# Reworked per-tile schedule of the local-attention layer (load ahead of the q/k turn, q/k transposes moved to the psY banks, V evacuation as its own event), with the high part of the probability split moved from VectorE to ScalarE

A Trainium2 kernel in raw Bass, reviewed for correctness before it was run.

## The reference

~~~python
import numpy as np
import jax
import jax.numpy as jnp
def _softmax(x, axis=-1):
    return jax.nn.softmax(x, axis=axis)
def _gelu(x):
    return jax.nn.gelu(x, approximate=True)
def _silu(x):
    return jax.nn.silu(x)
def _sigmoid(x):
    return jax.nn.sigmoid(x)
def _layernorm(x, axis=-1, eps=1e-05):
    m = jnp.mean(x, axis=axis, keepdims=True)
    v = jnp.var(x, axis=axis, keepdims=True)
    return (x - m) / jnp.sqrt(v + eps)
def _scatter_add(tgt, idx, src, axis=0):
    return tgt.at[idx].add(src)
def _segment_sum(src, seg, n):
    return jax.ops.segment_sum(src, seg, n)
kernel_name = 'mk_recurrent_d1_jaxref_r8_784f33'
def setup_inputs(seed: int=0):
    np.random.seed(seed)
    _w = jnp.asarray
    def _L0_attn_setup():
        import jax, jax.numpy as jnp
        import numpy as np
        import math
        EPS_LN = 1e-05
        SCALE = 16.0
        def layer_norm(x, g):
            mean = jnp.mean(x, axis=-1, keepdims=True)
            var = jnp.var(x, axis=-1, keepdims=True)
            return (x - mean) * jax.lax.rsqrt(var + EPS_LN) * g
        def l2norm(t):
            n = jnp.linalg.norm(t, axis=-1, keepdims=True)
            return t / jnp.maximum(n, 1e-12)
        key = jax.random.key(seed)
        ks = jax.random.split(key, 4)
        b, n, dim, h, dh = (4, 256, 128, 8, 64)
        inner = h * dh
        x = jax.random.normal(ks[0], (b, n, dim), dtype=jnp.float32)
        Wq = jax.random.normal(ks[1], (dim, inner), dtype=jnp.float32) * dim ** (-0.5)
        Wkv = jax.random.normal(ks[2], (dim, 2 * dh), dtype=jnp.float32) * dim ** (-0.5)
        Wout = jax.random.normal(ks[3], (inner, dim), dtype=jnp.float32) * inner ** (-0.5)
        norm_g = jnp.ones((dim,), dtype=jnp.float32)
        out_norm_g = jnp.ones((dim,), dtype=jnp.float32)
        return {'x': x, 'norm_g': norm_g, 'Wq': Wq, 'Wkv': Wkv, 'Wout': Wout, 'out_norm_g': out_norm_g}
    _L0_attn_in = _L0_attn_setup()
    def _L0_ffn_setup():
        import jax, jax.numpy as jnp
        import numpy as np
        DIM = 128
        DEPTH = 2
        HEADS = 8
        DIM_HEAD = 64
        WINDOW = 64
        INNER = HEADS * DIM_HEAD
        HID = int(DIM * 4 * 2 / 3)
        B, N = (2, 1024)
        QK_SCALE = 8.0
        def shift_token(t):
            t1, t2 = jnp.split(t, 2, axis=-1)
            t2 = jnp.pad(t2, ((0, 0), (1, 0), (0, 0)))[:, :-1]
            return jnp.concatenate([t1, t2], axis=-1)
        def l2norm(t):
            return t / jnp.clip(jnp.linalg.norm(t, axis=-1, keepdims=True), 1e-12)
        def rotate_half(x):
            x1, x2 = jnp.split(x, 2, axis=-1)
            return jnp.concatenate([-x2, x1], axis=-1)
        def rotary_xpos(q, k):
            n = q.shape[-2]
            half_idx = jnp.arange(0, DIM_HEAD, 2, dtype=jnp.float32)
            inv_freq = 1.0 / 10000.0 ** (half_idx / DIM_HEAD)
            t = jnp.arange(n, dtype=jnp.float32)
            freqs = t[:, None] * inv_freq[None, :]
            freqs = jnp.concatenate([freqs, freqs], axis=-1)
            base = (half_idx + 0.4 * DIM_HEAD) / (1.4 * DIM_HEAD)
            power = (t - n // 2) / float(WINDOW // 2)
            scale = base[None, :] ** power[:, None]
            scale = jnp.concatenate([scale, scale], axis=-1)
            cos, sin = (jnp.cos(freqs), jnp.sin(freqs))
            q = q * cos * scale + rotate_half(q) * sin * scale
            k = k * cos / scale + rotate_half(k) * sin / scale
            return (q, k)
        def local_attention(q, k, v):
            b, h, n, d = q.shape
            w = n // WINDOW
            bq = q.reshape(b, h, w, WINDOW, d) * QK_SCALE
            bk = k.reshape(b, h, w, WINDOW, d)
            bv = v.reshape(b, h, w, WINDOW, d)
            def look_around(t):
                p = jnp.pad(t, ((0, 0), (0, 0), (1, 0), (0, 0), (0, 0)))
                return jnp.concatenate([p[:, :, :w], p[:, :, 1:]], axis=3)
            bk, bv = (look_around(bk), look_around(bv))
            bt = jnp.arange(n).reshape(w, WINDOW)
            btp = jnp.pad(bt, ((1, 0), (0, 0)), constant_values=-1)
            btk = jnp.concatenate([btp[:w], btp[1:]], axis=1)
            sim = jnp.einsum('bhwid,bhwjd->bhwij', bq, bk)
            i = bt[:, :, None]
            j = btk[:, None, :]
            mask = (i < j) | (i > j + WINDOW) | (j == -1)
            sim = jnp.where(mask, -jnp.finfo(sim.dtype).max, sim)
            attn = jax.nn.softmax(sim, axis=-1)
            out = jnp.einsum('bhwij,bhwjd->bhwid', attn, bv)
            return out.reshape(b, h, n, d)
        def _layer(x, wqkv, qs, ksc, wo, lg, lb, w1, b1, w2, b2):
            b, n, _ = x.shape
            h = shift_token(x)
            qkv = h @ wqkv
            q, k, v = jnp.split(qkv, 3, axis=-1)
            to_heads = lambda t: t.reshape(b, n, HEADS, DIM_HEAD).transpose(0, 2, 1, 3)
            q, k, v = (to_heads(q), to_heads(k), to_heads(v))
            q = l2norm(q) * qs
            k = l2norm(k) * ksc
            q, k = rotary_xpos(q, k)
            o = local_attention(q, k, v)
            o = o.transpose(0, 2, 1, 3).reshape(b, n, INNER)
            x = x + o @ wo
            h = shift_token(x)
            mu = h.mean(-1, keepdims=True)
            var = h.var(-1, keepdims=True)
            h = (h - mu) / jnp.sqrt(var + 1e-05) * lg + lb
            h = h @ w1 + b1
            a, g = jnp.split(h, 2, axis=-1)
            h = a * jax.nn.gelu(g, approximate=False)
            x = x + h @ w2 + b2
            return x
        key = jax.random.key(seed)
        ks = jax.random.split(key, 6)
        return {'x': jax.random.normal(ks[0], (B, N, DIM), jnp.float32), 'wqkv': jax.random.normal(ks[1], (DEPTH, DIM, 3 * INNER), jnp.float32) * 0.02, 'q_scale': jnp.ones((DEPTH, DIM_HEAD), jnp.float32), 'k_scale': jnp.ones((DEPTH, DIM_HEAD), jnp.float32), 'wo': jax.random.normal(ks[2], (DEPTH, INNER, DIM), jnp.float32) * 0.02, 'ln_g': jnp.ones((DEPTH, DIM), jnp.float32), 'ln_b': jnp.zeros((DEPTH, DIM), jnp.float32), 'w1': jax.random.normal(ks[3], (DEPTH, DIM, 2 * HID), jnp.float32) * 0.02, 'b1': jnp.zeros((DEPTH, 2 * HID), jnp.float32), 'w2': jax.random.normal(ks[4], (DEPTH, HID, DIM), jnp.float32) * 0.02, 'b2': jnp.zeros((DEPTH, DIM), jnp.float32)}
    _L0_ffn_in = _L0_ffn_setup()
    _d = {'L0_attn_x': _L0_attn_in['x'], 'L0_attn_norm_g': _L0_attn_in['norm_g'], 'L0_attn_Wq': _L0_attn_in['Wq'], 'L0_attn_Wkv': _L0_attn_in['Wkv'], 'L0_attn_Wout': _L0_attn_in['Wout'], 'L0_attn_out_norm_g': _L0_attn_in['out_norm_g'], 'L0_ffn_wqkv': _L0_ffn_in['wqkv'], 'L0_ffn_q_scale': _L0_ffn_in['q_scale'], 'L0_ffn_k_scale': _L0_ffn_in['k_scale'], 'L0_ffn_wo': _L0_ffn_in['wo'], 'L0_ffn_ln_g': _L0_ffn_in['ln_g'], 'L0_ffn_ln_b': _L0_ffn_in['ln_b'], 'L0_ffn_w1': _L0_ffn_in['w1'], 'L0_ffn_b1': _L0_ffn_in['b1'], 'L0_ffn_w2': _L0_ffn_in['w2'], 'L0_ffn_b2': _L0_ffn_in['b2']}
    _x0 = _d['L0_attn_x']
    _d['L0_attn_x'] = jax.random.normal(jax.random.fold_in(jax.random.key(seed), 1), (2, 1024, 128), dtype=_x0.dtype)
    del _x0
    return _d
def reference(L0_attn_x, L0_attn_norm_g, L0_attn_Wq, L0_attn_Wkv, L0_attn_Wout, L0_attn_out_norm_g, L0_ffn_wqkv, L0_ffn_q_scale, L0_ffn_k_scale, L0_ffn_wo, L0_ffn_ln_g, L0_ffn_ln_b, L0_ffn_w1, L0_ffn_b1, L0_ffn_w2, L0_ffn_b2):
    def _L0_attn_ref(x, norm_g, Wq, Wkv, Wout, out_norm_g):
        import jax, jax.numpy as jnp
        import numpy as np
        import math
        EPS_LN = 1e-05
        SCALE = 16.0
        def layer_norm(x, g):
            mean = jnp.mean(x, axis=-1, keepdims=True)
            var = jnp.var(x, axis=-1, keepdims=True)
            return (x - mean) * jax.lax.rsqrt(var + EPS_LN) * g
        def l2norm(t):
            n = jnp.linalg.norm(t, axis=-1, keepdims=True)
            return t / jnp.maximum(n, 1e-12)
        b, n, dim = x.shape
        h = 8
        dh = Wkv.shape[-1] // 2
        xn = layer_norm(x, norm_g)
        q = xn @ Wq
        kv = xn @ Wkv
        k, v = (kv[..., :dh], kv[..., dh:])
        q = q.reshape(b, n, h, dh).transpose(0, 2, 1, 3)
        q = q * SCALE
        q = l2norm(q)
        k = l2norm(k)
        rs = math.sqrt(SCALE)
        q = q * rs
        k = k * rs
        sim = jnp.einsum('bhid,bjd->bhij', q, k)
        attn = jax.nn.softmax(sim.astype(jnp.float32), axis=-1).astype(sim.dtype)
        out = jnp.einsum('bhij,bjd->bhid', attn, v)
        out = out.transpose(0, 2, 1, 3).reshape(b, n, h * dh)
        out = out @ Wout
        return layer_norm(out, out_norm_g)
    def _L0_ffn_ref(x, wqkv, q_scale, k_scale, wo, ln_g, ln_b, w1, b1, w2, b2):
        import jax, jax.numpy as jnp
        import numpy as np
        DIM = 128
        DEPTH = 2
        HEADS = 8
        DIM_HEAD = 64
        WINDOW = 64
        INNER = HEADS * DIM_HEAD
        HID = int(DIM * 4 * 2 / 3)
        B, N = (2, 1024)
        QK_SCALE = 8.0
        def shift_token(t):
            t1, t2 = jnp.split(t, 2, axis=-1)
            t2 = jnp.pad(t2, ((0, 0), (1, 0), (0, 0)))[:, :-1]
            return jnp.concatenate([t1, t2], axis=-1)
        def l2norm(t):
            return t / jnp.clip(jnp.linalg.norm(t, axis=-1, keepdims=True), 1e-12)
        def rotate_half(x):
            x1, x2 = jnp.split(x, 2, axis=-1)
            return jnp.concatenate([-x2, x1], axis=-1)
        def rotary_xpos(q, k):
            n = q.shape[-2]
            half_idx = jnp.arange(0, DIM_HEAD, 2, dtype=jnp.float32)
            inv_freq = 1.0 / 10000.0 ** (half_idx / DIM_HEAD)
            t = jnp.arange(n, dtype=jnp.float32)
            freqs = t[:, None] * inv_freq[None, :]
            freqs = jnp.concatenate([freqs, freqs], axis=-1)
            base = (half_idx + 0.4 * DIM_HEAD) / (1.4 * DIM_HEAD)
            power = (t - n // 2) / float(WINDOW // 2)
            scale = base[None, :] ** power[:, None]
            scale = jnp.concatenate([scale, scale], axis=-1)
            cos, sin = (jnp.cos(freqs), jnp.sin(freqs))
            q = q * cos * scale + rotate_half(q) * sin * scale
            k = k * cos / scale + rotate_half(k) * sin / scale
            return (q, k)
        def local_attention(q, k, v):
            b, h, n, d = q.shape
            w = n // WINDOW
            bq = q.reshape(b, h, w, WINDOW, d) * QK_SCALE
            bk = k.reshape(b, h, w, WINDOW, d)
            bv = v.reshape(b, h, w, WINDOW, d)
            def look_around(t):
                p = jnp.pad(t, ((0, 0), (0, 0), (1, 0), (0, 0), (0, 0)))
                return jnp.concatenate([p[:, :, :w], p[:, :, 1:]], axis=3)
            bk, bv = (look_around(bk), look_around(bv))
            bt = jnp.arange(n).reshape(w, WINDOW)
            btp = jnp.pad(bt, ((1, 0), (0, 0)), constant_values=-1)
            btk = jnp.concatenate([btp[:w], btp[1:]], axis=1)
            sim = jnp.einsum('bhwid,bhwjd->bhwij', bq, bk)
            i = bt[:, :, None]
            j = btk[:, None, :]
            mask = (i < j) | (i > j + WINDOW) | (j == -1)
            sim = jnp.where(mask, -jnp.finfo(sim.dtype).max, sim)
            attn = jax.nn.softmax(sim, axis=-1)
            out = jnp.einsum('bhwij,bhwjd->bhwid', attn, bv)
            return out.reshape(b, h, n, d)
        def _layer(x, wqkv, qs, ksc, wo, lg, lb, w1, b1, w2, b2):
            b, n, _ = x.shape
            h = shift_token(x)
            qkv = h @ wqkv
            q, k, v = jnp.split(qkv, 3, axis=-1)
            to_heads = lambda t: t.reshape(b, n, HEADS, DIM_HEAD).transpose(0, 2, 1, 3)
            q, k, v = (to_heads(q), to_heads(k), to_heads(v))
            q = l2norm(q) * qs
            k = l2norm(k) * ksc
            q, k = rotary_xpos(q, k)
            o = local_attention(q, k, v)
            o = o.transpose(0, 2, 1, 3).reshape(b, n, INNER)
            x = x + o @ wo
            h = shift_token(x)
            mu = h.mean(-1, keepdims=True)
            var = h.var(-1, keepdims=True)
            h = (h - mu) / jnp.sqrt(var + 1e-05) * lg + lb
            h = h @ w1 + b1
            a, g = jnp.split(h, 2, axis=-1)
            h = a * jax.nn.gelu(g, approximate=False)
            x = x + h @ w2 + b2
            return x
        for l in range(DEPTH):
            x = _layer(x, wqkv[l], q_scale[l], k_scale[l], wo[l], ln_g[l], ln_b[l], w1[l], b1[l], w2[l], b2[l])
        return x
    x = L0_attn_x
    xn = _layernorm(x, axis=-1)
    s = _L0_attn_ref(xn, L0_attn_norm_g, L0_attn_Wq, L0_attn_Wkv, L0_attn_Wout, L0_attn_out_norm_g)
    g = _silu(_L0_ffn_ref(xn, L0_ffn_wqkv, L0_ffn_q_scale, L0_ffn_k_scale, L0_ffn_wo, L0_ffn_ln_g, L0_ffn_ln_b, L0_ffn_w1, L0_ffn_b1, L0_ffn_w2, L0_ffn_b2))
    x = x + s * g
    return x
_drawn_inputs = setup_inputs
def setup_inputs(seed=0):
    import zlib
    import numpy as np
    out = dict(_drawn_inputs(seed))
    spreads = {'L0_attn_norm_g': (1.0, 0.2),
     'L0_attn_out_norm_g': (1.0, 0.2),
     'L0_ffn_q_scale': (1.0, 0.6),
     'L0_ffn_k_scale': (1.0, 0.6),
     'L0_ffn_ln_g': (1.0, 0.6),
     'L0_ffn_ln_b': (0.0, 0.8),
     'L0_ffn_b1': (0.0, 0.8),
     'L0_ffn_b2': (0.0, 0.322)}
    factors = {'L0_ffn_wqkv': 3.616, 'L0_ffn_wo': 3.615, 'L0_ffn_w1': 5.562, 'L0_ffn_w2': 5.485}
    for name, (base, spread) in spreads.items():
        noise = np.random.default_rng([zlib.crc32(name.encode()), seed]).standard_normal(out[name].shape)
        drawn = base * np.exp(spread * noise) if base else spread * noise
        out[name] = jnp.asarray(drawn.astype(out[name].dtype))
    for name, factor in factors.items():
        out[name] = (out[name] * factor).astype(out[name].dtype)
    return out
~~~

## The kernel before

This version passed the check below.

Parts that the change does not touch are left out, as marked.

~~~python
import concourse.bass as bass
from concourse import mybir
from contextlib import ExitStack
import numpy as np
def gated_mqa_local_block(nc, x, norm_g, wq, wkv, wout, out_norm_g, wqkv, q_scale, k_scale, wo, ln_g, ln_b,
                          w1, b1, w2, b2, rope, ident_in, identh_in, shift_in, mask_in, keep_in, out):
    f32, f32r, f16, bf16 = mybir.dt.float32, mybir.dt.float32r, mybir.dt.float16, mybir.dt.bfloat16
    ALU, ACT, AX = mybir.AluOpType, mybir.ActivationFunctionType, mybir.AxisListType
    P = 128
    B, N, DIM = x.shape
    TILES = B * N // P
    TB = N // P
    DEPTH, _, QKV = wqkv.shape
    INNER = QKV // 3
    DH = q_scale.shape[1]
    HEADS = INNER // DH
    PAIRS = HEADS // 2
    HID = w2.shape[1]
    CH = -(-HID // P)
    TAIL = HID - (CH - 1) * P
    GROUP = 4
    HALF = P // 2
    HV = DH + 1
    VW = 2 * DH + 2
    EPS = 1e-5
    TINY = 1e-24
    QS = 64.0
    GROUPS = DEPTH * TILES // GROUP
    MICRO = 512
    CPU = TB // 2
    CPT = PAIRS * CPU
    CPG = TILES * CPT // GROUPS
    AHEAD = 2
    RING = 4
    ATT_SCALE = 16.0 / (QS * QS)
    with ExitStack() as ctx:
        def sb(name, shape, dt=f32):
            return ctx.enter_context(nc.sbuf_tensor(name, shape, dt))
        def sem(name):
            return ctx.enter_context(nc.semaphore(name))
# ... lines 41 to 87 left out
        p_lo = sb("p_lo", [P, RING, MICRO], f32r)
        rqk = sb("rqk", [P, 2 * INNER])
        x1 = sb("x1", [P, GROUP + 1, DIM])
        v_own = sb("v_own", [P, GROUP, HEADS, HV])
# ... lines 92 to 102 left out
        rot = sq
        qT = sb("qT", [P, PAIRS, P])
        kT = sb("kT", [P, 2, PAIRS, P])
        mx = sb("mx", [P, HEADS])
        o_dummy = sb("o_dummy", [P, 1])
# ... lines 108 to 113 left out
        psX = ctx.enter_context(nc.psum_tensor("psX", [P, 1024], f32))
        psY = ctx.enter_context(nc.psum_tensor("psY", [P, 1024], f32))
        psZ = ctx.enter_context(nc.psum_tensor("psZ", [P, 512], f32))
        psS = ctx.enter_context(nc.psum_tensor("psS", [P, 2, MICRO], f32))
        psV = ctx.enter_context(nc.psum_tensor("psV", [P, 512], f32))
        head_of = [psX, psY]
        psS16 = psS[:, :, :].rearrange("p a b -> p (a b)")
        s_w = sem("s_w")
        s_x = sem("s_x")
        s_w1 = sem("s_w1")
        s_out = sem("s_out")
        dch = sem("dch")
        s_init = sem("s_init")
        s_pow = sem("s_pow")
        s_pq = sem("s_pq")
        s_tab = sem("s_tab")
        a_st = sem("a_st")
        a_T = sem("a_T")
        a_Ts = sem("a_Ts")
        n_done = sem("n_done")
        a_proj = sem("a_proj")
        a_sq = sem("a_sq")
        a_split = sem("a_split")
        a_tr = sem("a_tr")
        a_trs = sem("a_trs")
        a_qk = sem("a_qk")
        a_exp = sem("a_exp")
        a_hl = sem("a_hl")
        a_pv = sem("a_pv")
        a_hi = sem("a_hi")
        a_or = sem("a_or")
        a_o = sem("a_o")
        a_oT = sem("a_oT")
        a_oTs = sem("a_oTs")
        a_wo = sem("a_wo")
        a_lin = sem("a_lin")
        f_st = sem("f_st")
        f_xT = sem("f_xT")
        f_hT = sem("f_hT")
        f_proj = sem("f_proj")
        f_sq = sem("f_sq")
        f_v = sem("f_v")
        f_n = sem("f_n")
        f_c = sem("f_c")
        f_rope = sem("f_rope")
        f_tr = sem("f_tr")
        f_trs = sem("f_trs")
        f_s = sem("f_s")
        f_sub = sem("f_sub")
        f_exp = sem("f_exp")
        f_pT = sem("f_pT")
        f_pTs = sem("f_pTs")
        f_pv = sem("f_pv")
        f_o = sem("f_o")
        f_oT = sem("f_oT")
        f_oTs = sem("f_oTs")
        f_wo = sem("f_wo")
        f_x1 = sem("f_x1")
        m_sh = sem("m_sh")
        m_n = sem("m_n")
        m_T = sem("m_T")
        m_Ts = sem("m_Ts")
        m_u = sem("m_u")
        m_g = sem("m_g")
        m_h = sem("m_h")
        m_d = sem("m_d")
        m_x = sem("m_x")
        e_e = sem("e_e")
        START = RING
        counters = [a_T, a_Ts, a_exp, a_hi, a_hl, a_lin, a_o, a_oT, a_oTs, a_or, a_proj, a_pv, a_qk, a_split,
                    a_sq, a_st, a_tr, a_trs, a_wo, f_c, f_exp, f_hT, f_n, f_o, f_oT, f_oTs, f_pT, f_pTs, f_proj, f_pv,
                    f_rope, f_s, f_sq, f_st, f_sub, f_tr, f_trs, f_v, f_wo, f_x1, f_xT, m_T, m_Ts, m_d, m_g, m_h, m_n, m_sh, m_u, m_x]
        block = ctx.enter_context(nc.Block())
        N_W = 16 * (16 + DEPTH * (13 + 2 * CH))
        def group_events(last):
            m = 0
            for u in range(GROUP):
                more = u + 1 < GROUP or not last
                plan = [("T", u), more and ("load", u + 1), 1, more and ("project", u + 1), ("scores", u), 2,
                        ("probs", u), 1, more and ("norm", u + 1), ("values", u), 1, ("turn", u), 1,
                        more and ("rope", u + 1), ("output", u)]
                if u == GROUP - 2:
                    plan.append(("finish", 0))
                if u == GROUP - 1:
                    plan += [("shift", 0), 2, ("layernorm", 0), ("turnh", 0), 1, ("up", 0), 5, ("down", 0),
                             ("finish", 1)]
                for p in plan:
                    if isinstance(p, tuple):
                        yield p
                    elif p:
                        for _ in range(p):
                            yield "micro", m
                            m += 1
            assert m == CPG
        def run(eng, do, prologue):
            prologue()
            with eng.Fori(0, GROUPS - 1) as g:
                for kind, u in group_events(False):
                    do(kind, u, g, False)
            for kind, u in group_events(True):
                do(kind, u, GROUPS - 1, True)
        def place(g, u):
            if u == GROUP:
# ... lines 217 to 219 left out
        def micro_place(g, m):
            tile = m // CPT
            return g * CPG + m, g * (CPG // CPT) + tile, ((g * (CPG // CPT) + tile) // TB) * TB, m // CPU % PAIRS, m % CPU
        @block.sync
        def _(sp):
            for counter in counters:
                sp.sem_inc(counter, START)
            for c in range(4):
# ... lines 228 to 231 left out
            loads = [
                (ident[:, :], ident_in), (ng_sb[:, :], norm_g.rearrange("(p o) -> p o", o=1)),
                (wq_sb[:, :], wq), (wkv_sb[:, :], wkv),
                (identb[:, :], mask_in[0]), (identh[:, :], identh_in),
# ... lines 236 to 241 left out
                (shift[:, :, :], shift_in.rearrange("t p n -> p t n")),
                (keep[:, :], keep_in),
                (lng_sb[:, :], ln_g), (lnb_sb[:, :], ln_b),
            ]
            for l in range(DEPTH):
                loads += [(table[:, l, :, f, :], rope[f].rearrange("(t p) d -> p t d", p=P)) for f in range(4)]
                loads += [
                    (w2_sb[:, l, 0:CH - 1, :], w2[l, 0:(CH - 1) * P, :].rearrange("(c p) n -> p c n", p=P)),
# ... lines 250 to 266 left out
            with sp.Fori(0, DEPTH) as l:
                sp.wait_ge(m_u, START + l * (TILES // GROUP) * 2 * CH)
                sp.dma_start(w1_sb[:, :], w1[l]).then_inc(s_w1, 16)
            sp.wait_ge(a_qk, START + GROUPS * CPG)
            for c in range(4):
                t = TILES // 4
# ... lines 273 to 283 left out
        def _(pool):
# ... lines 285 to 293 left out
            pool.memset(p32[:, 0, 0:TILES], 1.0)
            pool.memset(p32[:, 0, TILES:2 * TILES], 0.0).then_inc(s_init, 1)
            for k in range(2):
                pool.wait_ge(s_pq, k + 1)
# ... lines 298 to 309 left out
            def pow_tile(u, g):
# ... lines 311 to 314 left out
                return R0 + n + extra + 1
            def do(kind, u, g, last):
                if kind == "project":
                    pool.wait_ge(s_pq, pow_tile(u, g))
                    pool.tensor_tensor(rn[:, :], ss[:, :], neg_half[:, :], ALU.pow).then_inc(s_pow, 1)
                elif kind == "norm":
                    n, l, _, t = place(g, u)
                    pool.wait_ge(f_n, START + n + 1)
                    src = qn[:, :].rearrange("p (k h d) -> p k h d", k=2, d=DH)
                    dst = rot[:, :].rearrange("p (k h d) -> p k h d", k=2, d=DH)
# ... lines 325 to 331 left out
                elif kind == "layernorm":
                    ready = g * (GROUP + 1) + GROUP + (1 if last else 2)
                    pool.wait_ge(s_pq, R0 + ready)
                    pool.tensor_tensor(frs[:, :], fvar[:, :], neg_half[:, 0:GROUP], ALU.pow).then_inc(s_pow, 1)
            def prologue():
                do("project", 0, 0, False)
                do("norm", 0, 0, False)
            run(pool, do, prologue)
            ROOTS = R0 + GROUPS * (GROUP + 1)
            pool.wait_ge(s_pq, ROOTS + 1)
            pool.tensor_tensor(rstd[:, :], var[:, :], neg_half[:, 0:TILES], ALU.pow).then_inc(s_pow, 1)
        @block.scalar
        def _(act):
            act.wait_ge(s_w, N_W)
            def front(t, u):
                act.wait_ge(a_T, START + t)
                act.wait_ge(n_done, 1)
                act.activation(xst[:, u, :], xnn[:, t, :], ACT.Copy).then_inc(a_st, 1)
                act.wait_ge(a_T, START + t + 1)
                act.activation(aT[:, u, :], psZ[:, 0:P], ACT.Copy, scale=ng_sb[:, 0:1]).then_inc(a_Ts, 1)
                act.wait_ge(a_proj, START + t + 1)
                act.wait_ge(s_pq, t + 2)
                act.activation(sq[:, 0:INNER + DH], head_of[u][:, 0:INNER + DH], ACT.Square).then_inc(a_sq, 1)
            def back(t, u):
                act.wait_ge(a_tr, START + t + 1)
                act.activation(qT16[:, t, :, :], psS[:, 0, :].bitcast(f16), ACT.Copy)
                act.activation(kT16[:, t, :, :], psS[:, 1, 0:P].bitcast(f16), ACT.Copy).then_inc(a_trs, 1)
            front(0, 0)
            with act.Fori(0, TILES // 2 - 1) as i:
                front(i * 2 + 1, 1)
                back(i * 2, 0)
                front(i * 2 + 2, 0)
                back(i * 2 + 1, 1)
            front(TILES - 1, 1)
            back(TILES - 2, 0)
            back(TILES - 1, 1)
            def do(kind, u, g, last):
                if kind == "micro":
                    if last and u + AHEAD >= CPG:
                        return
                    m, _, _, _, _ = micro_place(g, u + AHEAD)
                    exponentials(m, u + AHEAD)
                    return
                n, l, tile, _ = place(g, u)
                if kind == "load":
                    load(n, tile, g, u)
                elif kind == "project":
                    act.wait_ge(f_proj, START + n + 1)
                    act.wait_ge(f_rope, START + n)
                    act.activation(sq[:, :], psX[:, :], ACT.Square).then_inc(f_sq, 1)
                    src = psZ[:, 0:INNER].rearrange("p (h d) -> p h d", d=DH)
                    act.wait_ge(f_pv, START + n - 2)
                    act.activation(v_own[:, u % GROUP, :, 0:DH], src, ACT.Copy)
                    act.activation(v_mix[0:HALF, u % GROUP, :, 0:DH], src[0:HALF], ACT.Copy)
                    act.activation(v_mix[HALF:P, (u + 1) % GROUP, :, 0:DH], src[HALF:P], ACT.Copy).then_inc(f_v, 1)
                elif kind == "T":
                    act.wait_ge(f_tr, START + n + 1)
                    act.wait_ge(f_s, START + n)
                    act.activation(qT[:, :, :], psX[:, 0:512], ACT.Copy)
                    act.activation(kT[:, u % 2, :, :], psX[:, 512:1024], ACT.Copy).then_inc(f_trs, 1)
                elif kind == "scores":
                    act.wait_ge(f_sub, START + n + 1)
                    act.wait_ge(f_pT, START + n)
                    act.activation(pr[:, :], sc[:, :], ACT.Exp).then_inc(f_exp, 1)
                elif kind == "probs":
                    act.wait_ge(f_pT, START + n + 1)
                    act.wait_ge(f_pv, START + n)
                    act.activation(prT[:, :, :], psY[:, :], ACT.Copy).then_inc(f_pTs, 1)
                elif kind == "turn":
                    act.wait_ge(f_oT, START + n + 1)
                    act.wait_ge(f_wo, START + n)
                    act.activation(oT[:, :, :], psZ[:, 0:512], ACT.Copy).then_inc(f_oTs, 1)
                elif kind == "turnh":
                    act.wait_ge(m_T, START + g + 1)
                    act.activation(h2T[:, :], psZ[:, 0:512], ACT.Identity, scale=lng_sb[:, bass.ds(l, 1)],
                                   bias=lnb_sb[:, bass.ds(l, 1)]).then_inc(m_Ts, 1)
                elif kind == "up":
                    for c in range(CH):
                        rows = P if c < CH - 1 else TAIL
                        act.wait_ge(m_u, START + g * 2 * CH + 2 * c + 2)
                        act.activation(gT[0:rows, c, :], (psX, psY)[c % 2][0:rows, 512:1024], ACT.Gelu,
                                       bias=b1_sb[0:rows, l, 1, c:c + 1]).then_inc(m_g, 1)
                elif kind == "finish":
                    t = g * (CPG // CPT) + u
                    act.wait_ge(a_oT, START + t + 1)
                    act.activation(oaT[:, :, :], psY[:, 0:512], ACT.Copy).then_inc(a_oTs, 1)
            def exponentials(m, j):
                act.wait_ge(a_qk, START + m + 1)
                act.wait_ge(a_hl, START + m - RING + 1)
                act.activation(p32[:, j % RING, :], psS[:, j % 2, :], ACT.Exp, scale=ATT_SCALE).then_inc(a_exp, 1)
            def load(n, tile, g, u):
                act.wait_ge(m_x, START + g)
                act.wait_ge(f_xT, START + n - 1)
                act.activation(xst[:, u % 2, :], xs[:, tile, :], ACT.Copy).then_inc(f_st, 1)
            def prologue():
                load(0, 0, 0, 0)
                do("project", 0, 0, False)
                for m in range(AHEAD):
                    exponentials(m, m)
            run(act, do, prologue)
            act.wait_ge(m_x, START + GROUPS)
            act.wait_ge(a_qk, START + GROUPS * CPG)
            act.activation(e_silu, xs[:, :, :].rearrange("p t d -> p (t d)"),
                           ACT.Exp, scale=-1.0).then_inc(e_e, 1)
        @block.vector
        def _(dve):
            DVE = nc.vector
            class Chain:
                base = 0
                n = 0
            ch = Chain()
            def link(ins):
                ch.n += 1
                ins.then_inc(dch, 1)
                dve.wait_ge(dch, ch.base + ch.n)
            def statistics(stats, mean, variance, scratch):
                m0, m1, q0, q1 = (stats[:, :, c] for c in (1, 4, 2, 5))
                d, d2, m2 = (scratch[:, c, :] for c in range(3))
                DVE.tensor_tensor(mean, m0, m1, ALU.add)
# ... lines 451 to 455 left out
                return DVE.tensor_tensor(variance, m2, d2, ALU.add)
            def norm(dst, src, k):
                if k == 0:
                    dve.wait_ge(s_x, 64)
# ... lines 460 to 470 left out
            dve.wait_ge(s_init, 1)
            DVE.tensor_copy(v_r[:, :, 2 * DH:VW - 1], p32[:, 0, 0:TILES].unsqueeze(2))
            DVE.tensor_copy(v_r[:, :, VW - 1:VW], p32[:, 0, TILES:2 * TILES].unsqueeze(2)).then_inc(a_split, 1)
            norm(xs, x_in, 0)
            norm(xnn, xs, 1)
            DVE.memset(mx[:, 0:1], 0.0).then_inc(n_done, 1)
            ch.base, ch.n = ch.base + ch.n, 0
            A_STEPS = 6
            with dve.Fori(0, TILES // 2) as i:
                base0 = ch.base
                for u in range(2):
# ... lines 482 to 495 left out
                    DVE.tensor_copy(v_r[:, t, 0:DH], head_of[u][:, INNER + DH:INNER + 2 * DH]).then_inc(dch, 1)
                    dve.wait_ge(dch, base + 4)
                    DVE.tensor_tensor(v_r[:, t, DH:2 * DH], head_of[u][:, INNER + DH:INNER + 2 * DH],
                                      v_r[:, t, 0:DH].bitcast(f32), ALU.subtract).then_inc(dch, 1)
                    dve.wait_ge(a_tr, START + i * 2)
                    qf = qn[:, 0:INNER].rearrange("p (h d) -> p h d", d=DH)
                    kf = qn[:, INNER:INNER + DH]
                    DVE.tensor_copy(q16[:, u, :, 0, :], qf)
                    DVE.tensor_copy(k16[:, u, 0, 0, :], kf)
                    DVE.tensor_copy(k16[:, u, 1, 1, :], kf).then_inc(dch, 1)
                    dve.wait_ge(dch, base + 6)
                    DVE.tensor_tensor(q16[:, u, :, 1, :], qf, q16[:, u, :, 0, :], ALU.subtract)
                    DVE.tensor_tensor(k16[:, u, 0, 1, :], kf, k16[:, u, 0, 0, :], ALU.subtract)
                    DVE.tensor_tensor(k16[:, u, 1, 0, :], kf, k16[:, u, 0, 0, :], ALU.subtract).then_inc(a_split, 1)
            ch.base = ch.base + TILES * A_STEPS
            R0 = TILES + 2
            dve.wait_ge(s_tab, 1)
            def heads(t, k=HEADS):
                return t.rearrange("p (h d) -> p h d", h=k)
            def split(m, j):
                dve.wait_ge(a_exp, START + m + 1)
                dve.wait_ge(a_pv, START + m - RING + 1)
                DVE.tensor_copy(p_hi[:, j % RING, :], p32[:, j % RING, :]).then_inc(a_hi, 1)
                dve.wait_ge(a_hi, START + m + 1)
                DVE.tensor_tensor(p_lo[:, j % RING, :], p32[:, j % RING, :], p_hi[:, j % RING, :].bitcast(f32),
                                  ALU.subtract).then_inc(a_hl, 1)
            def average(g, j):
                _, t, _, hp, _ = micro_place(g, j)
                unit = g * (CPG // CPU) + j // CPU
                dve.wait_ge(a_pv, START + (unit + 1) * CPU)
                if hp == 0:
                    dve.wait_ge(a_oT, START + t)
                pv = heads(psV[:, 0:2 * VW], 2)
                DVE.reciprocal(rden[:, 0:2], pv[:, :, 2 * DH])
                DVE.tensor_reduce(oa[:, 2 * hp:2 * hp + 2, :],
                                  pv[:, :, 0:2 * DH].rearrange("p h (a d) -> p h d a", a=2), AX.X,
                                  ALU.add).then_inc(a_or, 1)
                dve.wait_ge(a_or, START + unit + 1)
                DVE.tensor_tensor(oa[:, 2 * hp:2 * hp + 2, :], oa[:, 2 * hp:2 * hp + 2, :],
                                  rden[:, 0:2].unsqueeze(2).to_broadcast([P, 2, DH]), ALU.mult).then_inc(a_o, 1)
            def do(kind, u, g, last):
                if kind == "micro":
                    if not (last and u + AHEAD >= CPG):
                        m, _, _, _, _ = micro_place(g, u + AHEAD)
                        split(m, u + AHEAD)
# ... lines 541 to 543 left out
                n, l, tile, t = place(g, u)
                if kind == "load":
                    dve.wait_ge(f_xT, START + n + 1)
                    dve.wait_ge(f_proj, START + n)
# ... lines 548 to 550 left out
                    if u % GROUP < GROUP - 1:
                        DVE.tensor_copy(nxt, psZ[HALF:P, P - 1:P]).then_inc(f_hT, 1)
                    else:
                        DVE.tensor_scalar(nxt, psZ[HALF:P, P - 1:P], keep[HALF:P, bass.ds(g % (TB // GROUP), 1)],
                                          None, ALU.mult).then_inc(f_hT, 1)
                elif kind == "project":
                    dve.wait_ge(f_sq, START + n + 1)
                    link(DVE.tensor_reduce(ss[:, :], heads(sq[:, :], 2 * HEADS), AX.X, ALU.add))
                    DVE.tensor_scalar(ss[:, :], ss[:, :], TINY, None, ALU.max).then_inc(s_pq, 1)
                elif kind == "norm":
                    dve.wait_ge(s_pow, R0 + n + g + 1)
                    dve.wait_ge(f_c, START + n)
                    DVE.tensor_tensor(heads(qn[:, :], 2 * HEADS), heads(psX[:, :], 2 * HEADS),
                                      rn[:, :].unsqueeze(2).to_broadcast([P, 2 * HEADS, DH]),
                                      ALU.mult).then_inc(f_n, 1)
                    dve.wait_ge(f_n, START + n + 1)
                    dve.wait_ge(f_tr, START + n)
                    for k in range(2):
                        part = slice(k * INNER, (k + 1) * INNER)
                        last_ = DVE.tensor_tensor(heads(rqk[:, part]), heads(qn[:, part]),
                                                  table[:, l, t, k:k + 1, :].to_broadcast([P, HEADS, DH]), ALU.mult)
                    link(last_)
                elif kind == "rope":
                    dve.wait_ge(f_c, START + n + 1)
                    DVE.tensor_tensor(rqk[:, :], rqk[:, :], rot[:, :], ALU.add).then_inc(f_rope, 1)
                elif kind == "scores":
                    dve.wait_ge(f_s, START + n + 1)
# ... lines 578 to 582 left out
                elif kind == "values":
# ... lines 584 to 588 left out
                    for k in range(2):
                        last_ = DVE.tensor_tensor(
                            heads(o[:, k * INNER // 2:(k + 1) * INNER // 2], PAIRS), pv[:, k, :, 0:DH],
                            frd[:, k * PAIRS:(k + 1) * PAIRS].unsqueeze(2).to_broadcast([P, PAIRS, DH]), ALU.mult)
                    last_.then_inc(f_o, 1)
                elif kind == "output":
                    dve.wait_ge(f_wo, START + n + 1)
                    DVE.tensor_tensor(x1[:, u + 1, :], psZ[:, 0:DIM], xs[:, tile, :], ALU.add).then_inc(f_x1, 1)
                elif kind == "layernorm":
# ... lines 598 to 603 left out
                    statistics(fbn, fmean[:, :], fvar[:, :], fscr).then_inc(s_pq, 1)
                    dve.wait_ge(s_pow, R0 + g * (GROUP + 1) + GROUP + (1 if last else 2))
                    for i in range(GROUP):
                        last_ = DVE.tensor_scalar(h2[:, i, :], h2[:, i, :], fmean[:, i:i + 1], frs[:, i:i + 1],
# ... lines 608 to 622 left out
                elif kind == "finish":
                    t = g * (CPG // CPT) + u
                    dve.wait_ge(a_wo, START + t + 1)
                    DVE.tensor_scalar(xnn[:, t, :], psY[:, 512:512 + DIM], 1.0, None, ALU.mult)
                    DVE.bn_stats(bn[:, t, :], psY[:, 512:512 + DIM]).then_inc(a_lin, 1)
            def prologue():
                do("load", 0, 0, False)
# ... lines 630 to 634 left out
            GROUP_STEPS = 4 * GROUP + 5
# ... lines 636 to 643 left out
            for kind, u in group_events(True):
                do(kind, u, GROUPS - 1, True)
            dve.wait_ge(a_lin, START + TILES)
            ROOTS = R0 + GROUPS * (GROUP + 1)
            statistics(bn, mean[:, :], var[:, :], scr).then_inc(s_pq, 1)
# ... lines 649 to 666 left out
        def _(pe):
            PE = nc.tensor
# ... lines 669 to 671 left out
            def front(t, u):
                pe.wait_ge(a_st, START + t + 1)
                pe.wait_ge(a_Ts, START + t)
                PE.transpose(psZ[:, 0:P], xst[:, u, :], ident[:, :]).then_inc(a_T, 1)
                pe.wait_ge(a_Ts, START + t + 1)
                pe.wait_ge(a_split, START + t)
                PE.matmul(head_of[u][:, 0:INNER], aT[:, u, :], wq_sb[:, :], **one)
                PE.matmul(head_of[u][:, INNER:INNER + 2 * DH], aT[:, u, :], wkv_sb[:, :], **one).then_inc(a_proj, 1)
            def back(t, u):
                pe.wait_ge(a_split, START + t + 2)
                pe.wait_ge(a_trs, START + t)
                for h in range(HEADS):
                    PE.transpose(psS[:, 0, h * HALF:(h + 1) * HALF].bitcast(f16),
                                 q16[:, u, h, :, :].rearrange("p a d -> p (a d)"), identh[:, :])
                for k in range(2):
                    last = PE.transpose(psS[:, 1, k * HALF:(k + 1) * HALF].bitcast(f16),
                                        k16[:, u, k, :, :].rearrange("p a d -> p (a d)"), identh[:, :])
                last.then_inc(a_tr, 1)
# ... lines 690 to 699 left out
            def queries(g, j):
                m, tile, kb, hp, c = micro_place(g, j)
                pe.wait_ge(a_exp, START + m - 1)
                for k in range(2):
                    for part in range(2):
                        last_ = PE.matmul(psS[:, j % 2, k * 256:(k + 1) * 256], kT16[:, kb + 2 * c + k, part, :],
                                          qT16[:, tile, 2 * hp:2 * hp + 2, :], start=(part == 0), stop=(part == 1))
                last_.then_inc(a_qk, 1)
            def values(g, j):
                m, _, kb, _, c = micro_place(g, j)
                if c == 0:
                    pe.wait_ge(a_o, START + g * (CPG // CPU) + j // CPU)
                pe.wait_ge(a_hl, START + m + 1)
                for k in range(2):
                    for pi, part in enumerate((p_hi, p_lo)):
                        for h in range(2):
                            last_ = PE.matmul(psV[:, h * VW:(h + 1) * VW],
                                              part[:, j % RING, k * 256 + h * P:k * 256 + (h + 1) * P],
                                              v_r[:, kb + 2 * c + k, :],
                                              start=(c == 0 and k == 0 and pi == 0 and h == 0),
                                              stop=(c == CPU - 1 and k == 1 and pi == 1), skip_group_check=True)
                last_.then_inc(a_pv, 1)
            def do(kind, u, g, last):
                if kind == "micro":
                    if not (last and u + AHEAD >= CPG):
                        queries(g, u + AHEAD)
                    values(g, u)
                    return
                n, l, _, t = place(g, u)
                if kind == "load":
                    pe.wait_ge(f_st, START + n + 1)
                    pe.wait_ge(f_x1, START + n - 1)
                    pe.wait_ge(m_x, START + g)
                    PE.transpose(psZ[:, 0:P], xst[:, u % 2, :], ident[:, :]).then_inc(f_xT, 1)
                elif kind == "project":
                    pe.wait_ge(f_hT, START + n + 1)
                    pe.wait_ge(f_trs, START + n)
                    for k, dst in enumerate((psX[:, 0:512], psX[:, 512:1024], psZ[:, :])):
                        last_ = PE.matmul(dst, hT[:, u % 2, 0:P], wqkv_sb[:, l, k * INNER:(k + 1) * INNER], **one)
                    last_.then_inc(f_proj, 1)
                elif kind == "T":
                    pe.wait_ge(f_rope, START + n + 1)
                    if u == 0:
                        pe.wait_ge(m_h, START + g * CH)
                    for k in range(2 * PAIRS):
                        last_ = PE.transpose(psX[:, k * P:(k + 1) * P], rqk[:, k * P:(k + 1) * P], ident[:, :])
                    last_.then_inc(f_tr, 1)
                elif kind == "scores":
                    pe.wait_ge(f_trs, START + n + 1)
                    pe.wait_ge(f_o, START + n)
                    pe.wait_ge(a_lin, START + g * (CPG // CPT) + (1 if u == GROUP - 1 else 0))
                    for r in range(2):
                        PE.matmul(heads(psY[:, r * 512:(r + 1) * 512], PAIRS), identb[:, :],
                                  mask[:, bass.ds(t, 1), :].to_broadcast([P, PAIRS, P]),
                                  start=True, stop=False, skip_group_check=True)
                    rows = [slice(0, HALF), slice(HALF, P)]
                    cur, prev = u % 2, (u + 1) % 2
                    for k in range(PAIRS):
                        for r in range(2):
                            col = r * 512 + k * P
                            q, kc, kp = qT[rows[r], k, :], kT[rows[r], cur, k, :], kT[rows[r], prev, k, :]
                            acc = dict(start=False, stop=(k == PAIRS - 1), skip_group_check=True)
                            PE.matmul(psY[0:HALF, col:col + HALF], q[:, 0:HALF], kc[:, 0:HALF], **acc)
                            PE.matmul(psY[0:HALF, col + HALF:col + P], q[:, 0:HALF], kp[:, HALF:P], **acc)
                            last_ = PE.matmul(psY[HALF:P, col:col + P], q[:, HALF:P], kc, **acc)
                    last_.then_inc(f_s, 1)
                elif kind == "probs":
                    pe.wait_ge(f_exp, START + n + 1)
                    for k in range(HEADS):
                        last_ = PE.transpose(psY[:, k * P:(k + 1) * P], pr[:, k * P:(k + 1) * P], ident[:, :])
                    last_.then_inc(f_pT, 1)
                elif kind == "values":
                    pe.wait_ge(f_pTs, START + n + 1)
                    for h in range(HEADS):
                        at = (h % 2) * PAIRS + h // 2
                        col = (h // PAIRS) * 512 + (h % PAIRS) * HV
                        PE.matmul(psY[0:HALF, col:col + HV], prT[:, at, 0:HALF], v_mix[:, u, h, :], **one)
                        last_ = PE.matmul(psY[HALF:P, col:col + HV], prT[:, at, HALF:P], v_own[:, u, h, :], **one)
                    last_.then_inc(f_pv, 1)
                elif kind == "turn":
                    pe.wait_ge(f_o, START + n + 1)
                    pe.wait_ge(f_v, START + n + (1 if last and u == GROUP - 1 else 2))
                    for k in range(PAIRS):
                        last_ = PE.transpose(psZ[:, k * P:(k + 1) * P], o[:, k * P:(k + 1) * P], ident[:, :])
                    last_.then_inc(f_oT, 1)
                elif kind == "output":
                    pe.wait_ge(f_oTs, START + n + 1)
                    for k in range(PAIRS):
                        last_ = PE.matmul(psZ[:, 0:DIM], oT[:, k, :], wo_sb[:, l, k, :],
                                          start=(k == 0), stop=(k == PAIRS - 1))
                    last_.then_inc(f_wo, 1)
                elif kind == "shift":
                    pe.wait_ge(f_x1, START + g * GROUP + GROUP)
                    for i in range(GROUP):
                        dst = psZ[:, i * HALF:(i + 1) * HALF]
                        PE.matmul(dst, shift[:, 0, :], x1[:, i + 1, HALF:P], start=True, stop=False)
                        last_ = PE.matmul(dst, shift[:, 1, :], x1[:, i, HALF:P], start=False, stop=True)
                    last_.then_inc(m_sh, 1)
                elif kind == "turnh":
                    pe.wait_ge(m_n, START + g + 1)
                    for i in range(GROUP):
                        last_ = PE.transpose(psZ[:, i * P:(i + 1) * P], h2[:, i, :], ident[:, :])
                    last_.then_inc(m_T, 1)
                elif kind == "up":
                    pe.wait_ge(m_Ts, START + g + 1)
                    pe.wait_ge(s_w1, l * 16 + 16)
                    pe.wait_ge(f_n, START + g * GROUP + GROUP + (0 if last else 1))
                    pe.wait_ge(f_o, START + g * GROUP + GROUP)
                    for c in range(CH):
                        rows = P if c < CH - 1 else TAIL
# ... lines 810 to 823 left out
                elif kind == "finish":
                    t = g * (CPG // CPT) + u
                    pe.wait_ge(a_o, START + (t + 1) * PAIRS)
                    if u == 0:
                        pe.wait_ge(f_o, START + g * GROUP + GROUP - 1)
                    oflat = oa[:, :, :].rearrange("p h d -> p (h d)")
                    for k in range(PAIRS):
                        last_ = PE.transpose(psY[:, k * P:(k + 1) * P], oflat[:, k * P:(k + 1) * P], ident[:, :])
                    last_.then_inc(a_oT, 1)
                    pe.wait_ge(a_oTs, START + t + 1)
                    for k in range(PAIRS):
                        last_ = PE.matmul(psY[:, 512:512 + DIM], oaT[:, k, :], wout_sb[:, k, :],
# ... lines 836 to 846 left out
def kernel(**inputs):
# ... lines 848 to 858 left out
    B, N, D = arrays["L0_attn_x"].shape
    DH, WINDOW, P = arrays["L0_ffn_q_scale"].shape[1], 64, 128
# ... lines 861 to 884 left out
    args = [nc.dram_tensor("in_" + k, v.shape, mybir.dt.from_np(v.dtype), kind="ExternalInput").ap()
            for k, v in arrays.items()]
    out = nc.dram_tensor("out", (B, N, D), mybir.dt.float32, kind="ExternalOutput").ap()
# ... lines 888 to 891 left out
~~~

## The change

The change shortens the critical path of each tile and takes work off VectorE. The q/k transposes go to `psY`, so `psX` is free for the next projection once its norm has been read. The copy of V out of `psZ` becomes a separate `keep` event behind the scores, and load, norm and rope change places with their neighbours. For the global attention, ScalarE evaluates the exponential twice, into `p32` and into the f32r `p_hi`, so VectorE only subtracts to obtain `p_lo` and the semaphore `a_hi` disappears.

~~~diff
--- before.py
+++ after.py
@@ -139,9 +139,8 @@
         a_qk = sem("a_qk")
         a_exp = sem("a_exp")
         a_hl = sem("a_hl")
         a_pv = sem("a_pv")
-        a_hi = sem("a_hi")
         a_or = sem("a_or")
         a_o = sem("a_o")
         a_oT = sem("a_oT")
         a_oTs = sem("a_oTs")
@@ -179,20 +178,21 @@
         m_d = sem("m_d")
         m_x = sem("m_x")
         e_e = sem("e_e")
         START = RING
-        counters = [a_T, a_Ts, a_exp, a_hi, a_hl, a_lin, a_o, a_oT, a_oTs, a_or, a_proj, a_pv, a_qk, a_split,
+        counters = [a_T, a_Ts, a_exp, a_hl, a_lin, a_o, a_oT, a_oTs, a_or, a_proj, a_pv, a_qk, a_split,
                     a_sq, a_st, a_tr, a_trs, a_wo, f_c, f_exp, f_hT, f_n, f_o, f_oT, f_oTs, f_pT, f_pTs, f_proj, f_pv,
                     f_rope, f_s, f_sq, f_st, f_sub, f_tr, f_trs, f_v, f_wo, f_x1, f_xT, m_T, m_Ts, m_d, m_g, m_h, m_n, m_sh, m_u, m_x]
         block = ctx.enter_context(nc.Block())
         N_W = 16 * (16 + DEPTH * (13 + 2 * CH))
         def group_events(last):
             m = 0
             for u in range(GROUP):
                 more = u + 1 < GROUP or not last
-                plan = [("T", u), more and ("load", u + 1), 1, more and ("project", u + 1), ("scores", u), 2,
-                        ("probs", u), 1, more and ("norm", u + 1), ("values", u), 1, ("turn", u), 1,
-                        more and ("rope", u + 1), ("output", u)]
+                plan = [more and ("load", u + 1), ("T", u), 1, more and ("project", u + 1), ("scores", u), 1,
+                        more and ("keep", u + 1), 1,
+                        ("probs", u), 1, ("values", u), more and ("norm", u + 1), 1, ("turn", u), 1,
+                        ("output", u), more and ("rope", u + 1)]
                 if u == GROUP - 2:
                     plan.append(("finish", 0))
                 if u == GROUP - 1:
                     plan += [("shift", 0), 2, ("layernorm", 0), ("turnh", 0), 1, ("up", 0), 5, ("down", 0),
@@ -378,18 +378,19 @@
                 elif kind == "project":
                     act.wait_ge(f_proj, START + n + 1)
                     act.wait_ge(f_rope, START + n)
                     act.activation(sq[:, :], psX[:, :], ACT.Square).then_inc(f_sq, 1)
+                elif kind == "keep":
                     src = psZ[:, 0:INNER].rearrange("p (h d) -> p h d", d=DH)
                     act.wait_ge(f_pv, START + n - 2)
                     act.activation(v_own[:, u % GROUP, :, 0:DH], src, ACT.Copy)
                     act.activation(v_mix[0:HALF, u % GROUP, :, 0:DH], src[0:HALF], ACT.Copy)
                     act.activation(v_mix[HALF:P, (u + 1) % GROUP, :, 0:DH], src[HALF:P], ACT.Copy).then_inc(f_v, 1)
                 elif kind == "T":
                     act.wait_ge(f_tr, START + n + 1)
                     act.wait_ge(f_s, START + n)
-                    act.activation(qT[:, :, :], psX[:, 0:512], ACT.Copy)
-                    act.activation(kT[:, u % 2, :, :], psX[:, 512:1024], ACT.Copy).then_inc(f_trs, 1)
+                    act.activation(qT[:, :, :], psY[:, 0:512], ACT.Copy)
+                    act.activation(kT[:, u % 2, :, :], psY[:, 512:1024], ACT.Copy).then_inc(f_trs, 1)
                 elif kind == "scores":
                     act.wait_ge(f_sub, START + n + 1)
                     act.wait_ge(f_pT, START + n)
                     act.activation(pr[:, :], sc[:, :], ACT.Exp).then_inc(f_exp, 1)
@@ -416,17 +417,19 @@
                     act.wait_ge(a_oT, START + t + 1)
                     act.activation(oaT[:, :, :], psY[:, 0:512], ACT.Copy).then_inc(a_oTs, 1)
             def exponentials(m, j):
                 act.wait_ge(a_qk, START + m + 1)
-                act.wait_ge(a_hl, START + m - RING + 1)
-                act.activation(p32[:, j % RING, :], psS[:, j % 2, :], ACT.Exp, scale=ATT_SCALE).then_inc(a_exp, 1)
+                act.wait_ge(a_pv, START + m - RING + 1)
+                act.activation(p32[:, j % RING, :], psS[:, j % 2, :], ACT.Exp, scale=ATT_SCALE)
+                act.activation(p_hi[:, j % RING, :], psS[:, j % 2, :], ACT.Exp, scale=ATT_SCALE).then_inc(a_exp, 1)
             def load(n, tile, g, u):
                 act.wait_ge(m_x, START + g)
                 act.wait_ge(f_xT, START + n - 1)
                 act.activation(xst[:, u % 2, :], xs[:, tile, :], ACT.Copy).then_inc(f_st, 1)
             def prologue():
                 load(0, 0, 0, 0)
                 do("project", 0, 0, False)
+                do("keep", 0, 0, False)
                 for m in range(AHEAD):
                     exponentials(m, m)
             run(act, do, prologue)
             act.wait_ge(m_x, START + GROUPS)
@@ -513,11 +516,8 @@
             def heads(t, k=HEADS):
                 return t.rearrange("p (h d) -> p h d", h=k)
             def split(m, j):
                 dve.wait_ge(a_exp, START + m + 1)
-                dve.wait_ge(a_pv, START + m - RING + 1)
-                DVE.tensor_copy(p_hi[:, j % RING, :], p32[:, j % RING, :]).then_inc(a_hi, 1)
-                dve.wait_ge(a_hi, START + m + 1)
                 DVE.tensor_tensor(p_lo[:, j % RING, :], p32[:, j % RING, :], p_hi[:, j % RING, :].bitcast(f32),
                                   ALU.subtract).then_inc(a_hl, 1)
             def average(g, j):
                 _, t, _, hp, _ = micro_place(g, j)
@@ -732,23 +732,23 @@
                     pe.wait_ge(m_x, START + g)
                     PE.transpose(psZ[:, 0:P], xst[:, u % 2, :], ident[:, :]).then_inc(f_xT, 1)
                 elif kind == "project":
                     pe.wait_ge(f_hT, START + n + 1)
-                    pe.wait_ge(f_trs, START + n)
+                    pe.wait_ge(f_n, START + n)
                     for k, dst in enumerate((psX[:, 0:512], psX[:, 512:1024], psZ[:, :])):
                         last_ = PE.matmul(dst, hT[:, u % 2, 0:P], wqkv_sb[:, l, k * INNER:(k + 1) * INNER], **one)
                     last_.then_inc(f_proj, 1)
                 elif kind == "T":
                     pe.wait_ge(f_rope, START + n + 1)
+                    pe.wait_ge(f_o, START + n)
+                    pe.wait_ge(a_lin, START + g * (CPG // CPT) + (1 if u == GROUP - 1 else 0))
                     if u == 0:
                         pe.wait_ge(m_h, START + g * CH)
                     for k in range(2 * PAIRS):
-                        last_ = PE.transpose(psX[:, k * P:(k + 1) * P], rqk[:, k * P:(k + 1) * P], ident[:, :])
+                        last_ = PE.transpose(psY[:, k * P:(k + 1) * P], rqk[:, k * P:(k + 1) * P], ident[:, :])
                     last_.then_inc(f_tr, 1)
                 elif kind == "scores":
                     pe.wait_ge(f_trs, START + n + 1)
-                    pe.wait_ge(f_o, START + n)
-                    pe.wait_ge(a_lin, START + g * (CPG // CPT) + (1 if u == GROUP - 1 else 0))
                     for r in range(2):
                         PE.matmul(heads(psY[:, r * 512:(r + 1) * 512], PAIRS), identb[:, :],
                                   mask[:, bass.ds(t, 1), :].to_broadcast([P, PAIRS, P]),
                                   start=True, stop=False, skip_group_check=True)
~~~

## The check

The check is the build for the chip, then a run in the instruction-level simulator with its race detector on. The run must end, and the outputs must be finite and agree with the reference within bounds. The ways it can end:

A. it passes
B. a data race: two accesses to the same memory (SBUF, PSUM or DRAM) that nothing orders, a PSUM bank conflict among them
C. a semaphore race: a wait that different increments can meet, or an increment or clear that is not ordered with a wait and can change what the wait sees
D. deadlock or hang: instructions wait on each other for ever, whether the build finds the cycle, the simulator stops, or the run times out
E. NaN or inf turns up in an output or on the way
F. wrong values: finite, but they differ from the reference by more than the check allows
G. a read of memory that was never written or still holds another tile's data, or an access out of bounds
H. the build refuses the kernel: no space, an operand or instruction that the hardware rules do not allow, or a check of the builder such as low-precision accumulation
I. the chip stops the program with an error

## The review, before the run

Sizes used: GROUP=4, GROUPS=8, CPG=32, CPT=16, RING=START=4, AHEAD=2, CH=3. For event u, n is the current tile and n+1 the next one.

**Event list.** The new plan holds 1+1+1+1+1+1 = 6 micros per tile. With the 2+1+5 of the last tile that is 32, so `assert m == CPG` holds. Eighteen micros precede `finish 0`, which needs 16. Pool, VectorE and PE have no `keep` branch and fall through. Link counts per group do not change, because `split` never used `link`.

**psY, the riskiest move.** `T` now writes both banks.
- Earlier readers are VectorE in values(n-1), covered by `pe.wait_ge(f_o, START + n)`, and finish, covered by the moved `a_lin` wait. That wait is 2g for u=0..2 and 2g+1 for u=3; finish 0 stands at the end of u=2.
- Readers of `up` are covered by `m_h` at u=0.
- For the very first `T`, `f_rope` comes from VectorE after its attention loop, so `head_of[1]` has been read.
- `scores` overwrites psY only after `f_trs`, the increment on ScalarE's second copy. It may drop `f_o` and `a_lin`, since `T` waited for both earlier in PE order.

**psX.** project(n+1) waits for norm(n) through `f_n`. That norm follows `s_pow`, `s_pq` and `f_sq`, so ScalarE's Square has finished too. `up` waits for norm(4) through `f_n`. After `up`, T(0) with its `m_h` wait precedes project(1) on PE.

**psZ.** project writes V, `keep` reads it, and turn(n) waits `f_v` at n+2 (n+1 for the last tile).
- load(n+1), now first, waits `f_x1` at START+n and `m_x`, so output(n-1) and the previous group's tail are read.
- Tile 0 has no preceding turn. load(1) still waits `f_st`, which ScalarE raises after `do("keep", 0, 0, False)` in its program order, so the prologue is closed as well.

**V slots.** keep(k) overwrites `v_own` slot k%4 (last used by k-4) and the upper half of `v_mix` slot (k+1)%4 (last used by k-3). `f_pv` at START+k-2 covers both.

**Probability ring.** ScalarE waits `a_pv` at START+m-3, so PE values(m-4) is complete.
- values(m-4) itself waited `a_hl`, so VectorE's reads of `p32` and `p_hi` are ordered transitively.
- VectorE lost its direct `a_pv` wait before writing `p_lo`, but `a_exp` for m is raised after ScalarE passed that wait.
- `a_exp` sits on the second Exp. Both psS reads therefore precede queries(m+2), and both outputs precede the subtraction.

**Deadlock.** Every wait refers to an earlier event or to an earlier step of the same event:
- load needs output(n-1) and project(n); T needs rope(n), values(n-1) and finish.
- norm needs T(n) and Pool's previous norm; turn needs keep(n+1).
- exponentials at micro j need values(j-2).

All engines walk the same list, so no cycle forms. The initial START covers the small early thresholds.

**Semaphores.** `f_n`, `a_pv` and `a_exp` each have one running producer after SP's initial increment. `a_hi` is gone from `counters` and from all shown uses.

**Other reused buffers.** `sq`/`rot` is guarded by `f_rope`, `qn` by `f_c`, `rqk` by `f_tr`, `kT` by `f_s` and `hT` by `f_proj`. Swapping values with norm and output with rope touches disjoint buffers.

**Numerics.** Both exponentials take the same input and scale, so `p_hi` should be the rounded `p32` and the subtraction gives the residual. The place that deserves the least trust is this ScalarE write into `p_hi`: its declaration is not shown, and the split relies on the output conversion rounding as VectorE's copy did. If it did not round, `p_lo` would be zero and precision would fall to a single pass. The 4-byte bitcast fits f32r, and nothing shown forbids the write.

Chances: A 86%, B 4%, C 1%, D 3%, E 1%, F 3%, G 1%, H 1%, I 0%.

Forecast: A.

## The result

The version passed the check.

## Which parts matter

Each of these was run through the same check:

- the change without its part at lines 390 to 421 (from `act.activation(qT[:, :, :], psX[:, 0:512], ACT.Copy)`) of the kernel before: read memory that it had not written, or went out of bounds ("RuntimeError: Attempt to read data for sbuf tensor p_hi (id: 49) accessed memory that's uninitialized")
- the change without its part at lines 736 to 742 (from `pe.wait_ge(f_trs, START + n)`) of the kernel before: failed with a data race ("PsumBankConflict: PSUM bank conflict (core 0): PE WRITE(psY) and the earlier DVE READ(psY) both use PSUM bank 3, partitions 0-31, and nothing orders them: the earlier instruction is DVE instruction #361 and engine PE is only synchronized with DVE instructions through #359. Two engines may not access one 2048-byte PSUM bank within the same 32-partition quadrant at the same time, reads included and whether or not their bytes overlap (here partitions 0-127 on DVE and 0-127 on PE): the bank is one single-ported RAM per partition and the hardware does not arb")

## Why

The version passes, and the shown lines order the places treated below where the change removes or moves a guard.

**psY.** `T` now transposes into both psY banks. Its wait `pe.wait_ge(a_lin, START + g * (CPG // CPT) + (1 if u == GROUP - 1 else 0))` carries the weight. `finish` leaves two VectorE reads in `psY[:, 512:512 + DIM]`, a `tensor_scalar` and the `bn_stats` that raises `a_lin`. Take g=0. In VectorE's order `rope` for tile 3 comes first, then `finish 0`. PE's `T` for tile 3 waits `f_rope`, which vouches only up to that `rope`.

The run that leaves out the part from `pe.wait_ge(f_trs, START + n)` lacks the new waits. It fails with a PE write of psY bank 3 against VectorE instruction #361, with PE synchronized through #359. Two reads in bank 3 directly behind the `rope` fit that report. The message names no loop trip.

The accompanying `f_o` wait adds nothing in steady state: `turn` of the previous tile already waits `f_o` at `START + n + 1`, which is this tile's `START + n`. `scores` can therefore do without both waits, because PE runs `T` first.

**psX.** The old `f_trs` wait in `project` protected ScalarE's copies out of psX. Those copies now read psY, so of the per-tile events only the Square and the norm read psX; `up` uses it too, and `T` at `u == 0` still waits `m_h`. `pe.wait_ge(f_n, START + n)` covers the norm. The norm follows `s_pow`, `s_pq` and `f_sq`, and so the Square. In the loop the preceding `T` also implies this, since its `f_rope` comes after that norm on VectorE. In the new event order, relaxing this wait while `T` still wrote psX would have let a projection overwrite untaken transposes (not run).

**psZ and V.** `keep` has no `f_proj` wait of its own. ScalarE's earlier `project` event holds it, in program order. PE overwrites psZ in `turn` only after `f_v` at n+2, which is the next tile's `keep` (n+1 for the very last tile, which has no next one). `values` finds its V because ScalarE's `probs`, which raises `f_pTs`, follows the needed `keep` events. The prologue's `do("keep", 0, 0, False)` makes the count right. Without it, `turn` for tile 0 would wait for START+2 with only `keep` for tile 1 behind it. By the semaphores alone, ScalarE would then stop at its own `turn`, which waits `f_oT` (not run).

**Probability ring.** ScalarE now writes `p_hi`, which PE reads. The old wait on `a_hl` proves only that VectorE has finished its subtraction. `act.wait_ge(a_pv, START + m - RING + 1)` means that `values` of m-4 has finished. Those products waited `a_hl` themselves, so VectorE's reads of the slot are also done. `a_exp` sits on the second Exp, so `split` sees both tiles and may write `p_lo` without its old wait.

The run without the ScalarE part from `act.activation(qT[:, :, :], psX[:, 0:512], ACT.Copy)` stops on uninitialized `p_hi`. That shows the second Exp is now its only writer in time for `split`. That run also undid the `a_pv` wait and the psY copies, so it does not test them separately.

**Not settled.** No run isolates the `a_pv` wait, the `f_n` wait or the `keep` event. The pass shows that the numbers stay within bounds, but not how ScalarE's write to `p_hi` rounds.

## On a chip

The pass does not show that ScalarE's f32r write of `p_hi` rounds on the chip as the split needs; nothing shown settles that. The Trainium skill's ScalarE page says that the chip's `exp` is a piecewise cubic, measured off by up to 165 ULP on inputs in [1, 2). Its PSUM page says that a bank collision raises an error and can corrupt data, so the `a_lin` wait in `T` matters there too.

## The review in hindsight

The forecast was right. The deciding step was the psY paragraph, which counted the moved `a_lin` wait as 2g for the first three tiles and 2g+1 for the last, with `finish 0` at the end of u=2. The run without the new `T` waits confirmed that this place is load-bearing.

Two steps can be sharpened. The review rightly says that `f_o` in `T` covers the reads of `values` for the previous tile, but PE had already waited for the same value in `turn`; only `a_lin` adds an order there. "All engines walk the same list, so no cycle forms" rests on the review's premise that every wait refers to an earlier event or to an earlier step of the same event. The bullets above that sentence check the premise for some events and not for all.

The review also never said what orders `keep` before PE's read of V in `values`. The order exists, through ScalarE's program order and `f_pTs`. The place it trusted least, the rounding into `p_hi`, caused no failure, and the pass does not show which rounding took place.

## What to carry to other kernels

When work moves to another PSUM bank, list every engine that still accesses that bank and carry those waits to the first new writer. A read issued just after the increment that the writer waits for is not covered by it, as the bank 3 conflict showed. When a buffer gets a new writing engine, check that every reader now waits for that writer and that the writer waits, directly or through another wait, for every earlier reader of the buffer on every engine.
